# A change to a kernel

A Trainium2 kernel in Tile for eight cores. Each change is traced through the code before it is run; then its result is given, and at the end why.

## The inputs

From the reference program:

~~~python
kernel_name = 'mk_early_fusion_d1_tok_img256_r4_aef951'
~~~

The reference program's inputs, by name, type and shape, before any split over the cores:

~~~text
x: bfloat16 [4, 64, 56, 56]
txt: bfloat16 [4, 77, 64]
L0_tok_W1: bfloat16 [576, 64]
L0_tok_b1: bfloat16 [64]
L0_tok_W2: bfloat16 [64, 576]
L0_tok_b2: bfloat16 [576]
L0_tok_W3: bfloat16 [576, 64]
L0_tok_b3: bfloat16 [64]
L0_attn_W_Q: bfloat16 [64, 64]
L0_attn_W_V: bfloat16 [64, 64]
L0_attn_W_O: bfloat16 [64, 64]
L0_ffn_gate_w: bfloat16 [64, 8]
L0_ffn_gate_b: bfloat16 [8]
L0_ffn_W1: bfloat16 [8, 64, 128]
L0_ffn_b1: bfloat16 [8, 128]
L0_ffn_W2: bfloat16 [8, 128, 64]
L0_ffn_b2: bfloat16 [8, 64]
~~~

## The kernel

This version passes the check below. Parts that the changes do not touch are left out, as marked.

~~~python
import math
import numpy as np
import concourse.bass as bass
from concourse import mybir
# ... lines 5 to 10 stand in the diff
T = 3213
NI = 112
NT = 7
NP = NI + NT
NJ = 14
NC = NP * NJ
BOUNDS = [0, 401, 803, 1204, 1606, 2007, 2409, 2810, 3212, 3213]
W57 = 57
NS_SYNC = 7
# ... lines 20 to 25 left out
C_BB = C_BS + NJ
C_B2 = C_BB + NJ
C_HM = C_B2 + NJ
C_END = C_HM + 2
H_TRIG, H_PM, H_IV = 0, 1792, 1792 + 126
H_TRI = H_IV + 19 * NJ
H_END = H_TRI + 128
def input_shard_spec():
    b = ("core_a", "core_b")
    return {"x": (b, None, None, None), "txt": (b, None, None)}
# ... lines 36 to 43 left out
def _tables():
    cols = []
    for lev in range(3):
        bc = 2**lev
        bs = T // bc
        hf = bs // 2
# ... lines 50 to 58 left out
    st = np.array(BOUNDS[:-1])
    en = np.array(BOUNDS[1:])
    g9 = np.arange(9)
    pf, ph = [], []
    for half in range(2):
# ... lines 64 to 84 left out
        rsv = np.zeros((19, NJ, 9))
# ... lines 86 to 121 left out
    hm = np.stack([f[:, C_HM : C_HM + 2] for f in pf])
    return dict(
        pf=np.stack(pf).astype(np.float32),
        ph=np.stack(ph).astype(np.float16),
        hm=hm.astype(np.float32),
        eye=np.eye(128, dtype=np.float32),
    )
def _ns_schedule():
    l, cs = 2e-9, []
    for it in range(17):
# ... lines 132 to 138 left out
        cs.append((a, c))
    return cs
def kernel(tc, ins, outs):
    nc = tc.nc
    out = outs[0]
    tb = {k: nc.inline_tensor(v, name="c_" + k) for k, v in _tables().items()}
    pid = nc.partition_id()
    half = pid % 2
    with (
        tc.tile_pool(name="cst", bufs=1) as cst,
        tc.tile_pool(name="wk", bufs=1) as wk,
        tc.tile_pool(name="ch", bufs=2) as ch,
        tc.tile_pool(name="ps2", bufs=3, space=bass.MemoryType.PSUM) as ps2,
        tc.tile_pool(name="ps1", bufs=2, space=bass.MemoryType.PSUM) as ps1,
    ):
        def pbig(name):
            return ps2.tile([128, 2, 512], F32, name=name, tag="big")
        def pone(name, dt=F32):
            return ps1.tile([128, 512 if dt == F32 else 1024], dt, name=name, tag="one")
        V, G_, S_ = nc.vector, nc.gpsimd, nc.scalar
        mm = nc.tensor.matmul
        x = ins["x"]
# ... lines 161 to 167 stand in the diff
        halo = cst.tile([128, 1, 56], BF16, name="halo")
        for hp in range(2):
            nc.gpsimd.dma_start(out=halo[64 * hp : 64 * hp + 64], in_=x[0, :, bass.ds(28 - half, 1), :])
        hm = cst.tile([128, 2], F32, name="hm")
        nc.gpsimd.dma_start(out=hm[:], in_=tb["hm"][bass.ds(half, 1), :, :].rearrange("a p c -> (a p) c"))
        def load_pairs(eng, dst, src):
            s = src.rearrange("(c k) o -> c (k o)", k=9)
            eng.dma_start(out=dst[0:64].rearrange("p k o -> p (k o)"), in_=s)
            eng.dma_start(out=dst[64:128, 0:8].rearrange("p k o -> p (k o)"), in_=s[:, 64:576])
        w1s = cst.tile([128, 9, 64], BF16, name="w1s")
        load_pairs(nc.scalar, w1s, ins["L0_tok_W1"][:, :])
        w2 = cst.tile([64, 576], BF16, name="w2")
        nc.sync.dma_start(out=w2[:], in_=ins["L0_tok_W2"][:, :])
        b1 = cst.tile([64, 1], BF16, name="b1")
        nc.sync.dma_start(out=b1[:], in_=ins["L0_tok_b1"][:].rearrange("(c o) -> c o", o=1))
        b2r = cst.tile([128, 9], BF16, name="b2r")
        b2v = ins["L0_tok_b2"][:].rearrange("(c k) -> c k", k=9)
# ... lines 185 to 191 stand in the diff
        nc.sync.dma_start(out=txt[:], in_=ins["txt"][0, :, :])
        wv = cst.tile([64, 64], BF16, name="wv")
        nc.sync.dma_start(out=wv[:], in_=ins["L0_attn_W_V"][:, :])
        wo = cst.tile([64, 64], BF16, name="wo")
# ... lines 196 to 201 stand in the diff
        idb = cst.tile([128, 128], BF16, name="idb")
        V.tensor_copy(idb[:], idf[:])
        idh = cst.tile([128, 128], F16, name="idh")
        V.tensor_copy(idh[:], idf[:])
        id2 = cst.tile([64, 2, 64], F32, name="id2")
        G_.tensor_copy(id2[:], idf[0:64, 0:64].unsqueeze(1).to_broadcast([64, 2, 64]))
        NB = 1 + 31 * W57
        dbuf = cst.tile([128, NB], BF16, name="dbuf")
        ebuf = cst.tile([128, NB], BF16, name="ebuf")
# ... lines 211 to 213 left out
        G_.memset(ebuf[:, 0 : 29 * W57].rearrange("p (r c) -> p r c", c=W57)[:, :, 0:3], 0.0)
# ... lines 215 to 217 left out
        G_.tensor_copy(b2s[0:64], b2r[0:64])
        G_.tensor_copy(b2s[64:128, 0:8], b2r[64:128, 0:8])
        b3f = cst.tile([64, 1], F32, name="b3f")
        G_.tensor_copy(b3f[:], b3[:])
        def rows(buf, p0, r0, n, s):
# ... lines 223 to 233 stand in the diff
        CH = 7 * W57
        hT = cst.tile([64, NC + 2], F16, name="hT")
        hTj = hT[:, 0:NC].rearrange("p (j t) -> p j t", t=NP)
        def tok_h1(pr):
            n0 = pr * 2 * CH
            h1p = pbig("h1p")
            for cc in range(2):
                for m, (buf, off, K, tap) in enumerate(pairs):
                    o = off + n0 + cc * CH
                    mm(h1p[0:64, cc, 0:CH], lhsT=w1s[0:K, tap, :], rhs=buf[0:K, o : o + CH], start=(m == 0), stop=(m == 4))
            h1 = ch.tile([64, 2, CH], F16, name="h1")
            V.tensor_scalar(out=h1[:], in0=h1p[0:64, :, 0:CH], scalar1=b1f[:], scalar2=0.0, op0=ALU.add, op1=ALU.max)
            return h1
        def tok_rest(pr, h1):
            n0 = pr * 2 * CH
            hp = pbig("hp")
            def w3(m, ts):
                K, tap = pairs[m][2:]
                for cc in range(2):
                    mm(hp[0:64, cc, 0:CH], lhsT=w3s[0:K, tap, :], rhs=ts[0:K, cc * CH : (cc + 1) * CH], start=(m == 0), stop=(m == 4))
            prev = None
            for m, (buf, off, K, tap) in enumerate(pairs):
                sp = pbig("sp")
                for cc in range(2):
                    mm(sp[0:K, cc, 0:CH], lhsT=w2p[:, tap : tap + K // 64, :].rearrange("p k c -> p (k c)"), rhs=h1[:, cc, :], start=True, stop=True)
                if prev:
                    w3(*prev)
                s = ch.tile([128, 2 * CH], F16, name="s")
                S_.activation(out=s[0:K].rearrange("p (a c) -> p a c", a=2), in_=sp[0:K, :, 0:CH], func=ACT.Sigmoid, bias=b2s[0:K, tap : tap + 1])
                ts = ch.tile([128, 2 * CH], F16, name="ts")
                V.tensor_tensor(out=ts[0:K], in0=s[0:K], in1=buf[0:K, off + n0 : off + n0 + 2 * CH], op=ALU.mult)
                prev = (m, ts)
            w3(*prev)
            for cc in range(2):
                q = (pr * 2 + cc) * 28
                S_.activation(
                    out=hTj[:, :, q : q + 28].rearrange("p j (r u) -> p r u j", u=4),
                    in_=hp[0:64, cc, 0:CH].rearrange("p (r c) -> p r c", c=W57)[:, :, :56].rearrange("p r (u j) -> p r u j", j=NJ),
# ... lines 272 to 279 stand in the diff
        mm(m0[0:64, 0:64], lhsT=wq[:], rhs=wq[:], start=True, stop=True)
        rs_ = wk.tile([64, 1], F32, name="rs_")
        V.tensor_reduce(out=rs_[:], in_=m0[0:64, 0:64], axis=AX.X, op=ALU.add, apply_absolute_value=True)
        nc.tensor.transpose(m0[0:1, 64:128], rs_[:], idf[0:64, 0:64])
        r1 = wk.tile([1, 2], F32, name="r1")
        V.tensor_reduce(out=r1[:, 0:1], in_=m0[0:1, 64:128], axis=AX.X, op=ALU.max)
        V.reciprocal(r1[:, 1:2], r1[:, 0:1])
        ones1 = cst.tile([1, 128], F32, name="ones1")
        G_.memset(ones1[:], 1.0)
        mm(m0[0:64, 128:129], lhsT=ones1[:, 0:64], rhs=r1[:, 1:2], start=True, stop=True)
        alpha = wk.tile([64, 1], F32, name="alpha")
        V.tensor_copy(alpha[:], m0[0:64, 128:129])
        X = wk.tile([64, 64], F32, name="X", tag="X", bufs=2)
        V.tensor_scalar(out=X[:], in0=tA[0:64, 0:64], scalar1=alpha[:], scalar2=None, op0=ALU.mult)
# ... lines 294 to 306 stand in the diff
            NT_ = N[:, 0, :] if sym else N[:, 1, :]
# ... lines 308 to 315 stand in the diff
                V.scalar_tensor_tensor(out=Tt[:, 0:w], in0=N[:, 0:w], scalar=float(-c2 * a), in1=caI[:, 0:w], op0=ALU.mult, op1=ALU.add)
                n2 = pone("n2")
                mm(n2[0:64, 0:64], lhsT=NT_, rhs=N[:, 0, :], start=True, stop=True)
                if w == 2:
                    mm(n2[0:64, 64:128], lhsT=N[:, 0, :], rhs=NT_, start=True, stop=True)
                xp_ = n2
                xo = 128
            else:
                xp_ = pone("xp_")
                xo = 128
            if last:
                mm(xp_[0:64, xo : xo + 64], lhsT=X[:], rhs=NT_, start=True, stop=True)
            else:
                mm(xp_[0:64, xo : xo + 64], lhsT=NT_, rhs=X[:], start=True, stop=True)
            if it == NS_SYNC:
                mm(xp_[0:64, xo + 64 : xo + 128], lhsT=X[:], rhs=NT_, start=True, stop=True)
                XX = wk.tile([64, 2, 64], F32, name="XX")
                V.tensor_copy(XX[:].rearrange("p a c -> p (a c)"), xp_[0:64, xo : xo + 128])
                X = XX[:, 0, :]
                n2 = pone("n2")
                mm(n2[0:64, 0:64], lhsT=XX[:, 1, :], rhs=wqf[:], start=True, stop=True)
                mm(n2[0:64, 64:128], lhsT=wqf[:], rhs=XX[:, 1, :], start=True, stop=True)
                N = wk.tile([64, 2, 64], F32, name="N", tag="N", bufs=2)
                V.scalar_tensor_tensor(out=N[:].rearrange("p a c -> p (a c)"), in0=n2[0:64, 0:128], scalar=float(-c2), in1=caI[:].rearrange("p a c -> p (a c)"), op0=ALU.mult, op1=ALU.add)
                continue
            if not last:
                N = wk.tile([64, 2, 64], F32, name="N", tag="N", bufs=2)
                V.scalar_tensor_tensor(
                    out=N[:, 0:w].rearrange("p a c -> p (a c)"), in0=n2[0:64, 0 : 64 * w], scalar=float(c2 / c),
                    in1=Tt[:, 0:w].rearrange("p a c -> p (a c)"), op0=ALU.mult, op1=ALU.add,
                )
# ... lines 347 to 354 stand in the diff
        nc.gpsimd.dma_start(out=pf[:], in_=tb["pf"][bass.ds(half, 1), :, :].rearrange("a p c -> (a p) c"))
        fw1 = cst.tile([65, 8, 128], BF16, name="fw1")
        nc.gpsimd.dma_start(out=fw1[0:64], in_=ins["L0_ffn_W1"][:, :, :].rearrange("e d h -> d e h"))
        nc.gpsimd.dma_start(out=fw1[64:65], in_=ins["L0_ffn_b1"][:, :].rearrange("(o e) h -> o e h", o=1))
        fw2 = cst.tile([128, 8, 64], BF16, name="fw2")
        nc.gpsimd.dma_start(out=fw2[:], in_=ins["L0_ffn_W2"][:, :, :].rearrange("e h d -> h e d"))
        gw = cst.tile([65, 8], BF16, name="gw")
        nc.gpsimd.dma_start(out=gw[0:64], in_=ins["L0_ffn_gate_w"][:, :])
        nc.gpsimd.dma_start(out=gw[64:65], in_=ins["L0_ffn_gate_b"][:].rearrange("(o e) -> o e", o=1))
        fb2 = cst.tile([8, 64], BF16, name="fb2")
        nc.gpsimd.dma_start(out=fb2[:], in_=ins["L0_ffn_b2"][:, :])
        trig = ph[0:NP, 0:1792].rearrange("p (a j c) -> p a j c", a=2, c=64)
        opm = ph[0:NP, H_PM:H_IV].rearrange("p (j g) -> p j g", g=9)
        iv = ph[0:NP, H_IV:H_TRI].rearrange("p (j g) -> p j g", g=19)
# ... lines 369 to 453 stand in the diff
        stp = pone("stp")
        for jj in range(7):
            mm(stp[0:NP, 2 * NJ + jj : 3 * NJ : 7], lhsT=sqh[:, jj * NP : jj * NP + NP], rhs=o64[:], start=True, stop=True, skip_group_check=True)
        sqf = sqq[:].rearrange("p a c -> p (a c)")
        for j in range(NJ):
            mm(stp[0:NP, 2 * j : 2 * j + 2], lhsT=sqf[:, j * NP : j * NP + NP], rhs=blk[:], start=True, stop=True, skip_group_check=True)
# ... lines 460 to 497 stand in the diff
                mm(sgq[0:9, a * 128 : a * 128 + 128], lhsT=wi[:, j, a, :], rhs=rt[:, j, a].rearrange("p b c -> p (b c)"), start=(j == 0), stop=(j == NJ - 1))
        sgs = wk.tile([9, 2, 2, 64], F32, name="sgs")
        V.tensor_copy(sgs[:].rearrange("p a b c -> p (a b c)"), sgq[0:9, 0:256])
        V.tensor_tensor(out=payload[0:9, 0:128].rearrange("p (a c) -> p a c", a=2), in0=sgs[:, :, 0, :], in1=sgs[:, :, 1, :], op=ALU.add)
        slots = wk.tile([19, 8, 193], F32, name="slots")
        groups = [list(range(8))]
        with tc.collective(replica_groups=groups, shared_outs=[slots[:]], sems=1) as cc:
            (recv,) = cc.sems
            cc.remote_dma_broadcast_einops(slots[:], payload[:], remote_sem=recv, repeat="R p f -> S p R f")
            cc.wait_inc(recv, 16, acquire=[slots[:]])
        A = wk.tile([NP, NJ, 10], F32, name="A")
        dq = wk.tile([NP, NJ, 64], F32, name="dq")
        G_.tensor_tensor(out=dq[:], in0=qk[:, :, 0, :], in1=qk[:, :, 1, :], op=ALU.mult)
        dd = wk.tile([NP, NJ], F32, name="dd")
        V.tensor_reduce(out=dd[:], in_=dq[:], axis=AX.X, op=ALU.add)
        V.tensor_tensor(out=dd[:], in0=dd[:], in1=rqk[:, :, 0], op=ALU.mult)
        V.tensor_tensor(out=A[:, :, 9], in0=dd[:], in1=rqk[:, :, 1], op=ALU.mult)
        rps = pone("rps")
        for j in range(NJ):
            mm(rps[0:NP, 0:130].rearrange("p (a c) -> p a c", a=2), lhsT=tri, rhs=v[:, j, :].unsqueeze(1).to_broadcast([NP, 2, 65]), start=(j == 0), stop=False, skip_group_check=True)
        for j in range(7):
            mm(rps[0:NP, 65:130], lhsT=idh[0:NP, 0:NP], rhs=v[:, j, :], start=False, stop=(j == 6), skip_group_check=True)
        rsb = wk.tile([NP, 2, 65], F16, name="rsb")
        S_.copy(out=rsb[:].rearrange("p a c -> p (a c)"), in_=rps[0:NP, 0:130])
# ... lines 522 to 531 left out
        G_.tensor_scalar(out=o16[:], in0=pf[0:126, C_O126 : C_O126 + NP], scalar1=16.0, scalar2=None, op0=ALU.mult)
        tots = wk.tile([19, 193], F32, name="tots")
        pmv = slots[:].rearrange("p (b h) f -> p b h f", h=2)[:, bass.ds(pid // 2, 1)]
        V.tensor_tensor(out=tots[:].unsqueeze(1), in0=pmv[:, :, 0, :], in1=pmv[:, :, 1, :], op=ALU.add)
# ... lines 536 to 541 left out
        S_.copy(out=kT[:], in_=ftp[0:64, 16:25])
# ... lines 543 to 545 left out
        V.tensor_tensor(out=fbd[:], in0=fr[0:126, 0:9].unsqueeze(1).to_broadcast([126, NJ, 9]), in1=pf[0:126, C_B1 : C_B1 + NJ].unsqueeze(2).to_broadcast([126, NJ, 9]), op=ALU.mult)
        ft = pone("ft")
        mm(ft[0:NP, 0:126], lhsT=pf[0:126, C_O126 : C_O126 + NP], rhs=fbd[:].rearrange("p j g -> p (j g)"), start=True, stop=True)
        V.tensor_scalar(out=A[:, :, 0:9], in0=ft[0:NP, 0:126].rearrange("p (j g) -> p j g", g=9), scalar1=8.0, scalar2=None, op0=ALU.mult)
        sbp = pone("sbp")
        mm(sbp[0:126, 0:65], lhsT=pf[0:19, C_RSV : C_RSV + 126], rhs=tots[:, 128:193], start=True, stop=True)
        mm(sbp[0:126, 65:130], lhsT=pf[0:19, C_RB : C_RB + 126], rhs=tots[:, 128:193], start=True, stop=True)
        sbs = wk.tile([126, 2, 65], F32, name="sbs")
        S_.copy(out=sbs[:].rearrange("p a c -> p (a c)"), in_=sbp[0:126, 0:130])
        bdm = wk.tile([126, 2, NJ, 65], F16, name="bdm")
        for k, cc_ in ((1, C_BB), (0, C_BS)):
            G_.tensor_tensor(
                out=bdm[:, k], in0=sbs[:, k, :].unsqueeze(1).to_broadcast([126, NJ, 65]),
                in1=pf[0:126, cc_ : cc_ + NJ].unsqueeze(2).to_broadcast([126, NJ, 65]), op=ALU.mult,
            )
        for a in range(2):
            mm(Pp[0:NP, a, 0:455], lhsT=o16[:], rhs=bdm[:, 1, a * 7 : a * 7 + 7, :].rearrange("p j c -> p (j c)"), start=False, stop=True, skip_group_check=True)
        def bc10(t):
            return t.unsqueeze(2).to_broadcast([NP, NJ, 10])
# ... lines 565 to 567 left out
        dev = wk.tile([NP, NJ, 10], F32, name="dev")
        var = wk.tile([NP, NJ], F32, name="var")
        mx = wk.tile([NP, NJ], F32, name="mx")
        am = wk.tile([NP, NJ, 10], F32, name="am")
        V.tensor_tensor(out=w10[:], in0=A[:], in1=cn, op=ALU.mult)
        V.tensor_reduce(out=mean[:], in_=w10[:], axis=AX.X, op=ALU.add)
        V.tensor_tensor(out=dev[:], in0=A[:], in1=bc10(mean[:]), op=ALU.subtract)
        V.tensor_tensor(out=w10[:], in0=dev[:], in1=cn, op=ALU.mult)
# ... lines 576 to 592 stand in the diff
        V.reciprocal(Z[:], Z[:])
        V.tensor_tensor(out=Z[:], in0=Z[:], in1=pf[0:NP, C_IN : C_IN + NJ], op=ALU.mult)
        V.tensor_tensor(out=dev[:], in0=dev[:], in1=bc10(Z[:]), op=ALU.mult)
        D = wk.tile([NP, NJ, 9], F16, name="D")
        G_.memset(D[:], 0.0)
        V.tensor_tensor(out=D[:, :, 0:8], in0=dev[:, :, 0:8], in1=pfc(C_MF, 8), op=ALU.mult)
        pcw = wk.tile([NP, NJ, 9], F32, name="pcw")
        V.tensor_tensor(out=pcw[:], in0=dev[:, :, 0:9], in1=pfc(C_OH, 9), op=ALU.mult)
        pc = wk.tile([NP, NJ], F32, name="pc")
        V.tensor_reduce(out=pc[:], in_=pcw[:], axis=AX.X, op=ALU.add)
        dT = pone("dT", F16)
        nc.tensor.transpose(dT[0:126, 0:NP], D[:].rearrange("p j g -> p (j g)"), idh[0:NP, 0:NP])
        dTs = wk.tile([126, NP], F16, name="dTs")
        S_.copy(out=dTs[:], in_=dT[0:126, 0:NP])
        t1 = wk.tile([NP, NJ, 65], F16, name="t1")
        t2 = wk.tile([NP, NJ, 65], F16, name="t2")
        G_.tensor_tensor(out=t2[:], in0=v[:], in1=dev[:, :, 9:10].to_broadcast([NP, NJ, 65]), op=ALU.mult)
        x2 = wk.tile([NP, NJ, 64], F16, name="x2")
        sq = wk.tile([NP, NJ, 64], BF16, name="sq")
        s2 = wk.tile([NP, 2, NJ], F32, name="s2")
        r16 = wk.tile([NP, NJ], F16, name="r16")
        x2h = wk.tile([NP, NJ, 64], F16, name="x2h")
        x2T = wk.tile([65, NC], F16, name="x2T")
        G_.memset(x2T[64:65, :], 1.0)
        for a in range(2):
            js = slice(a * 7, a * 7 + 7)
            V.tensor_tensor(
                out=t1[:, js], in0=Pp[0:NP, a, 0:455].rearrange("p (j c) -> p j c", c=65),
                in1=pc[:, js].unsqueeze(2).to_broadcast([NP, 7, 65]), op=ALU.mult,
            )
        for a in range(2):
            js = slice(a * 7, a * 7 + 7)
            mm(yp[0:NP, a, 0:455], lhsT=dTs[:], rhs=bdm[:, 0, js, :].rearrange("p j c -> p (j c)"), start=False, stop=False, skip_group_check=True)
            mm(yp[0:NP, a, 0:455], lhsT=idh[0:NP, 0:NP], rhs=t1[:, js].rearrange("p j c -> p (j c)"), start=False, stop=False, skip_group_check=True)
            mm(yp[0:NP, a, 0:455], lhsT=idh[0:NP, 0:NP], rhs=t2[:, js].rearrange("p j c -> p (j c)"), start=False, stop=True, skip_group_check=True)
        def yv(a):
            return yp[0:NP, a, 0:455].rearrange("p (j c) -> p j c", c=65)
        for a in range(2):
            js = slice(a * 7, a * 7 + 7)
            m7 = wk.tile([NP, 7], F32, name="m7", bufs=2)
            V.tensor_copy(m7[:], yv(a)[:, :, 64])
# ... lines 634 to 641 stand in the diff
            xp = pone("xp", F16)
# ... lines 643 to 648 stand in the diff
        def bc8(t):
            return t.unsqueeze(2).to_broadcast([NP, NJ, 8])
        g0 = wk.tile([NP, NJ, 8], F32, name="g0")
        lgv = lg[0:NP, 0:112].rearrange("p (j e) -> p j e", e=8)
        gm = wk.tile([NP, NJ], F32, name="gm")
        V.tensor_reduce(out=gm[:], in_=lgv, axis=AX.X, op=ALU.max)
        V.tensor_tensor(out=g0[:], in0=lgv, in1=bc8(gm[:]), op=ALU.subtract)
# ... lines 656 to 662 stand in the diff
        V.tensor_tensor(out=g1[:], in0=g0[:], in1=bc8(gm[:]), op=ALU.is_ge)
        ge = wk.tile([NP, NJ, 8], F32, name="ge")
        V.tensor_scalar(out=ge[:], in0=th[:], scalar1=-1.0, scalar2=1.0, op0=ALU.mult, op1=ALU.add)
        V.reciprocal(ge[:], ge[:])
        V.scalar_tensor_tensor(out=ge[:], in0=th[:], scalar=1.0, in1=ge[:], op0=ALU.add, op1=ALU.mult)
        gz = wk.tile([NP, NJ], F32, name="gz")
        V.tensor_reduce(out=gz[:], in_=ge[:], axis=AX.X, op=ALU.add)
        V.reciprocal(gz[:], gz[:])
        V.tensor_tensor(out=g1[:], in0=g1[:], in1=ge[:], op=ALU.mult)
        cw = wk.tile([NP, NJ, 8], F32, name="cw")
        V.tensor_tensor(out=cw[:], in0=g1[:], in1=bc8(gz[:]), op=ALU.mult)
        cwh = wk.tile([NP, NJ, 8], F16, name="cwh")
        G_.tensor_copy(cwh[:], cw[:])
        cwTp = pone("cwTp", F16)
# ... lines 677 to 702 stand in the diff
            dst = yv(a)[:, jo : jo + nj, 0:64]
# ... lines 704 to 735 stand in the diff
~~~

## The check

Each version is built for the chip and then run in the instruction-level simulator with its race detector on. The run must end, and the outputs must be finite and agree with the reference within bounds. A version can fail by a data race, a semaphore race, a deadlock, NaN or inf, wrong values, a read of memory that it has not written, or a refusal by the build. The simulator fills memory that was never written with NaN and refuses most reads of bytes that still belong to an earlier tile. Tile gives a tile its slot at its first write; tiles of one tag take their slots in the order in which the code first writes them, while other ready work may be reordered; a deadlock over slots is found when the kernel is built.

## Change 1, to the kernel above

~~~diff
--- before.py
+++ after.py
@@ -5,6 +5,7 @@
 F32 = mybir.dt.float32
 F16 = mybir.dt.float16
 BF16 = mybir.dt.bfloat16
+I32 = mybir.dt.int32
 ACT = mybir.ActivationFunctionType
 ALU = mybir.AluOpType
 AX = mybir.AxisListType
@@ -161,7 +162,7 @@
         wq = cst.tile([64, 64], BF16, name="wq")
         nc.sync.dma_start(out=wq[:], in_=ins["L0_attn_W_Q"][:, :])
         idf = cst.tile([128, 128], F32, name="idf")
-        nc.gpsimd.dma_start(out=idf[:], in_=tb["eye"][:, :])
+        nc.sync.dma_start(out=idf[:], in_=tb["eye"][:, :])
         sm_x = cst.tile([128, 28, 56], BF16, name="sm_x")
         nc.scalar.dma_start(out=sm_x[0:64], in_=x[0, :, bass.ds(half * 28, 28), :])
         nc.sync.dma_start(out=sm_x[64:128], in_=x[0, :, bass.ds(half * 28, 28), :])
@@ -185,7 +186,7 @@
         nc.scalar.dma_start(out=b2r[0:64, :], in_=b2v)
         nc.sync.dma_start(out=b2r[64:128, 0:8], in_=b2v[:, 1:9])
         w3s = cst.tile([128, 9, 64], BF16, name="w3s")
-        load_pairs(nc.scalar, w3s, ins["L0_tok_W3"][:, :])
+        load_pairs(nc.sync, w3s, ins["L0_tok_W3"][:, :])
         b3 = cst.tile([64, 1], BF16, name="b3")
         nc.sync.dma_start(out=b3[:], in_=ins["L0_tok_b3"][:].rearrange("(c o) -> c o", o=1))
         txt = cst.tile([77, 64], BF16, name="txt")
@@ -196,6 +197,8 @@
         nc.sync.dma_start(out=wo[:], in_=ins["L0_attn_W_O"][:, :])
         warm = cst.tile([128, 512], BF16, name="warm")
         V.memset(warm[:], 0.0)
+        dum = cst.tile([128, 4], F32, name="dum")
+        S_.activation(out=dum[:, 0:1], in_=warm[:, 0:1], func=ACT.Sigmoid)
         wp = pone("wp")
         for _ in range(9):
             mm(wp[:], lhsT=warm[:, 0:128], rhs=warm[:], start=True, stop=True)
@@ -223,11 +226,11 @@
             a = 1 + r0 * W57 - s
             return buf[p0 : p0 + 64, a : a + n * W57].rearrange("p (r c) -> p r c", c=W57)[:, :, :56]
         V.tensor_copy(rows(dbuf, 0, 1, 28, 0), sm_x[0:64])
-        S_.copy(out=rows(ebuf, 0, 1, 28, 0), in_=sm_x[0:64])
+        V.tensor_copy(rows(ebuf, 0, 1, 28, 0), sm_x[0:64])
         V.tensor_copy(rows(dbuf, 64, 1, 28, 1), sm_x[64:128])
         V.tensor_copy(rows(ebuf, 64, 1, 28, 55), sm_x[64:128])
         for buf, p0, r, s, m in ((dbuf, 0, 0, 0, 0), (ebuf, 0, 0, 0, 0), (dbuf, 64, 0, 1, 0), (dbuf, 0, 29, 0, 1), (dbuf, 64, 29, 1, 1)):
-            G_.tensor_scalar(out=rows(buf, p0, r, 1, s), in0=halo[p0 : p0 + 64], scalar1=hm[p0 : p0 + 64, m : m + 1], scalar2=None, op0=ALU.mult)
+            V.tensor_scalar(out=rows(buf, p0, r, 1, s), in0=halo[p0 : p0 + 64], scalar1=hm[p0 : p0 + 64, m : m + 1], scalar2=None, op0=ALU.mult)
         pairs = [(dbuf, 0, 128, 0), (ebuf, 2, 128, 2), (dbuf, 58, 128, 4), (dbuf, 114, 128, 6), (dbuf, 116, 64, 8)]
         w2p = cst.tile([64, 9, 64], BF16, name="w2p")
         V.tensor_copy(w2p[:], w2[:].rearrange("p (c k) -> p k c", k=9))
@@ -272,8 +275,6 @@
                     func=ACT.Identity,
                     bias=b3f[:],
                 )
-        h1a = tok_h1(0)
-        h1b = tok_h1(1)
         tA = pone("tA", BF16)
         nc.tensor.transpose(tA[0:64, 0:64], wq[:], idb[0:64, 0:64])
         m0 = pone("m0")
@@ -294,13 +295,58 @@
         wqf = cst.tile([64, 64], F32, name="wqf")
         G_.tensor_copy(wqf[:], wq[:])
         cs = _ns_schedule()
-        caI = wk.tile([64, 2, 64], F32, name="caI", bufs=3)
+        cas = []
+        for i, (a, c) in enumerate(cs):
+            w = 1 if i <= NS_SYNC else 2
+            cas.append(wk.tile([64, w, 64], F32, name=f"caI{i}"))
+            G_.tensor_scalar(out=cas[i][:], in0=id2[:, 0:w], scalar1=float(c * a), scalar2=0.0, op0=ALU.mult, op1=ALU.add)
+        caI = cas[0]
         a, c = cs[0]
-        G_.tensor_scalar(out=caI[:], in0=id2[:], scalar1=float(c * a), scalar2=0.0, op0=ALU.mult, op1=ALU.add)
         N = wk.tile([64, 2, 64], F32, name="N", tag="N", bufs=2)
         nal = wk.tile([64, 1], F32, name="nal")
         V.tensor_scalar(out=nal[:], in0=alpha[:], scalar1=float(-c), scalar2=None, op0=ALU.mult)
         V.scalar_tensor_tensor(out=N[:, 0, :], in0=m0[0:64, 0:64], scalar=nal[:], in1=caI[:, 0, :], op0=ALU.mult, op1=ALU.add)
+        cen = cst.tile([64, 64], F32, name="cen")
+        G_.tensor_scalar(out=cen[:], in0=idf[0:64, 0:64], scalar1=1.0, scalar2=-1.0 / 64, op0=ALU.mult, op1=ALU.add)
+        cenh = cst.tile([64, 64], F16, name="cenh")
+        G_.tensor_copy(cenh[:], cen[:])
+        i65 = cst.tile([64, 65], F16, name="i65")
+        G_.memset(i65[:], 1.0 / 64)
+        G_.tensor_copy(i65[:, 0:64], idf[0:64, 0:64])
+        qkw = cst.tile([64, 128], BF16, name="qkw")
+        vw = cst.tile([64, 65], F16, name="vw")
+        woT_p = pone("woT_p", BF16)
+        nc.tensor.transpose(woT_p[0:64, 0:64], wo[:], idb[0:64, 0:64])
+        woT = cst.tile([64, 64], BF16, name="woT")
+        S_.copy(out=woT[:], in_=woT_p[0:64, 0:64])
+        mv_p = pone("mv_p")
+        mm(mv_p[0:64, 0:64], lhsT=wv[:], rhs=woT[:], start=True, stop=True)
+        mv = wk.tile([64, 65], F32, name="mv")
+        S_.copy(out=mv[:, 0:64], in_=mv_p[0:64, 0:64])
+        V.tensor_reduce(out=mv[:, 64:65], in_=mv[:, 0:64], axis=AX.X, op=ALU.add)
+        V.tensor_scalar(out=mv[:, 64:65], in0=mv[:, 64:65], scalar1=1.0 / 64, scalar2=None, op0=ALU.mult)
+        mvc = pone("mvc")
+        mm(mvc[0:64, 0:65], lhsT=cen[:], rhs=mv[:], start=True, stop=True)
+        mm(mvc[0:64, 128:192], lhsT=cen[:], rhs=wqf[:], start=True, stop=True)
+        S_.copy(out=vw[:], in_=mvc[0:64, 0:65])
+        S_.copy(out=qkw[:, 0:64], in_=mvc[0:64, 128:192])
+        tx = pone("tx", BF16)
+        nc.tensor.transpose(tx[0:64, 0:77], txt[:], idb[0:77, 0:77])
+        G_.memset(hTj[:, :, NI:NP], 0.0)
+        G_.memset(hT[:, NC : NC + 2], 0.0)
+        V.tensor_scalar(
+            out=hTj[:, 0:11, NI:NP],
+            in0=tx[0:64, 0:77].rearrange("p (t j) -> p j t", j=11),
+            scalar1=hm[0:64, 0:1], scalar2=None, op0=ALU.mult,
+        )
+        eps = cst.tile([128, 1], F32, name="eps")
+        G_.memset(eps[:], 1e-5)
+        blk = cst.tile([128, 2], BF16, name="blk")
+        G_.memset(blk[:], 0.0)
+        G_.memset(blk[0:64, 0:1], 1.0)
+        G_.memset(blk[64:128, 1:2], 1.0)
+        o64 = cst.tile([128, 2], BF16, name="o64")
+        G_.tensor_scalar(out=o64[:], in0=blk[:], scalar1=1.0 / 64, scalar2=0.0, op0=ALU.mult, op1=ALU.add)
         for it in range(17):
             a, c = cs[it]
             sym = it <= NS_SYNC
@@ -308,8 +354,7 @@
             last = it == 16
             if not last:
                 a2, c2 = cs[it + 1]
-                caI = wk.tile([64, 2, 64], F32, name="caI", bufs=3)
-                G_.tensor_scalar(out=caI[:], in0=id2[:], scalar1=float(c2 * a2), scalar2=0.0, op0=ALU.mult, op1=ALU.add)
+                caI = cas[it + 1]
             w = 1 if it + 1 <= NS_SYNC else 2
             if not last and it != NS_SYNC:
                 Tt = wk.tile([64, 2, 64], F32, name="Tt", bufs=2)
@@ -347,8 +392,9 @@
             X = wk.tile([64, 64], F32, name="X", tag="X", bufs=2)
             V.tensor_copy(X[:], xp_[0:64, xo : xo + 64])
         wkT = X
-        tok_rest(0, h1a)
-        tok_rest(1, h1b)
+        pk = pone("pk")
+        mm(pk[0:64, 0:64], lhsT=cen[:], rhs=wkT[:], start=True, stop=True)
+        S_.copy(out=qkw[:, 64:128], in_=pk[0:64, 0:64])
         ph = cst.tile([128, H_END], F16, name="ph")
         nc.gpsimd.dma_start(out=ph[:], in_=tb["ph"][bass.ds(half, 1), :, :].rearrange("a p c -> (a p) c"))
         pf = cst.tile([128, C_END], F32, name="pf")
@@ -369,85 +415,53 @@
         tri = ph[0:NP, H_TRI : H_TRI + NP]
         def pfc(c0, w):
             return pf[0:NP, c0 : c0 + NJ * w].rearrange("p (j g) -> p j g", g=w)
-        cen = cst.tile([64, 64], F32, name="cen")
-        G_.tensor_scalar(out=cen[:], in0=idf[0:64, 0:64], scalar1=1.0, scalar2=-1.0 / 64, op0=ALU.mult, op1=ALU.add)
-        cenh = cst.tile([64, 64], F16, name="cenh")
-        G_.tensor_copy(cenh[:], cen[:])
-        i65 = cst.tile([64, 65], F16, name="i65")
-        G_.memset(i65[:], 1.0 / 64)
-        G_.tensor_copy(i65[:, 0:64], idf[0:64, 0:64])
-        qkw = cst.tile([64, 128], BF16, name="qkw")
-        vw = cst.tile([64, 65], F16, name="vw")
-        woT_p = pone("woT_p", BF16)
-        nc.tensor.transpose(woT_p[0:64, 0:64], wo[:], idb[0:64, 0:64])
-        woT = cst.tile([64, 64], BF16, name="woT")
-        S_.copy(out=woT[:], in_=woT_p[0:64, 0:64])
-        mv_p = pone("mv_p")
-        mm(mv_p[0:64, 0:64], lhsT=wv[:], rhs=woT[:], start=True, stop=True)
-        mv = wk.tile([64, 65], F32, name="mv")
-        S_.copy(out=mv[:, 0:64], in_=mv_p[0:64, 0:64])
-        V.tensor_reduce(out=mv[:, 64:65], in_=mv[:, 0:64], axis=AX.X, op=ALU.add)
-        V.tensor_scalar(out=mv[:, 64:65], in0=mv[:, 64:65], scalar1=1.0 / 64, scalar2=None, op0=ALU.mult)
-        mvc = pone("mvc")
-        mm(mvc[0:64, 0:65], lhsT=cen[:], rhs=mv[:], start=True, stop=True)
-        mm(mvc[0:64, 128:192], lhsT=cen[:], rhs=wqf[:], start=True, stop=True)
-        S_.copy(out=vw[:], in_=mvc[0:64, 0:65])
-        S_.copy(out=qkw[:, 0:64], in_=mvc[0:64, 128:192])
-        pk = pone("pk")
-        mm(pk[0:64, 0:64], lhsT=cen[:], rhs=wkT[:], start=True, stop=True)
-        S_.copy(out=qkw[:, 64:128], in_=pk[0:64, 0:64])
-        rep8 = cst.tile([8, NJ, 8], BF16, name="rep8")
-        G_.tensor_copy(rep8[:], idb[0:8, 0:8].unsqueeze(1).to_broadcast([8, NJ, 8]))
-        b2p = pone("b2p")
-        mm(b2p[0:112, 0:64], lhsT=rep8[:].rearrange("p j e -> p (j e)"), rhs=fb2[:], start=True, stop=True)
-        b2sb = wk.tile([112, 64], F32, name="b2sb")
-        S_.copy(out=b2sb[:], in_=b2p[0:112, 0:64])
-        b2bd = cst.tile([112, NJ, 64], F16, name="b2bd")
-        G_.tensor_tensor(
-            out=b2bd[:],
-            in0=b2sb[:].unsqueeze(1).to_broadcast([112, NJ, 64]),
-            in1=pf[0:112, C_B2 : C_B2 + NJ].unsqueeze(2).to_broadcast([112, NJ, 64]),
-            op=ALU.mult,
-        )
-        tx = pone("tx", BF16)
-        nc.tensor.transpose(tx[0:64, 0:77], txt[:], idb[0:77, 0:77])
-        G_.memset(hTj[:, :, NI:NP], 0.0)
-        G_.memset(hT[:, NC : NC + 2], 0.0)
-        V.tensor_scalar(
-            out=hTj[:, 0:11, NI:NP],
-            in0=tx[0:64, 0:77].rearrange("p (t j) -> p j t", j=11),
-            scalar1=hm[0:64, 0:1], scalar2=None, op0=ALU.mult,
-        )
-        pw = cst.tile([128, 2], F32, name="pw")
-        G_.memset(pw[:, 0:1], 0.5)
-        G_.memset(pw[:, 1:2], -0.5)
-        blk = cst.tile([128, 2], BF16, name="blk")
-        G_.memset(blk[:], 0.0)
-        G_.memset(blk[0:64, 0:1], 1.0)
-        G_.memset(blk[64:128, 1:2], 1.0)
-        o64 = cst.tile([128, 2], BF16, name="o64")
-        G_.tensor_scalar(out=o64[:], in0=blk[:], scalar1=1.0 / 64, scalar2=0.0, op0=ALU.mult, op1=ALU.add)
+        h1a = tok_h1(0)
+        h1b = tok_h1(1)
+        tok_rest(0, h1a)
+        tok_rest(1, h1b)
+        def rsqrt(xin, shape, name):
+            y = wk.tile(shape, F32, name=name + "y")
+            t = wk.tile(shape, F32, name=name + "t")
+            yi = y[:].bitcast(I32)
+            V.tensor_scalar(out=yi, in0=xin.bitcast(I32), scalar1=1, scalar2=None, op0=ALU.logical_shift_right)
+            V.tensor_scalar(out=yi, in0=yi, scalar1=-1, scalar2=0x5F3759DF, op0=ALU.mult, op1=ALU.add)
+            for _ in range(2):
+                V.tensor_tensor(out=t[:], in0=y[:], in1=y[:], op=ALU.mult)
+                V.scalar_tensor_tensor(out=t[:], in0=t[:], scalar=-0.5, in1=xin, op0=ALU.mult, op1=ALU.mult)
+                V.scalar_tensor_tensor(out=y[:], in0=t[:], scalar=1.5, in1=y[:], op0=ALU.add, op1=ALU.mult)
+            return y
         HC = NC // 2
-        hcp = pbig("hcp")
-        for a in range(2):
-            for k, (c0, n) in enumerate(((0, 417), (417, 416))):
-                mm(hcp[64 * a : 64 * a + 64, k, 0:417], lhsT=cenh[:], rhs=hT[:, a * HC + c0 : a * HC + c0 + 417], start=True, stop=True)
+        qk = wk.tile([NP, NJ, 2, 64], BF16, name="qk")
+        rt = wk.tile([NP, NJ, 2, 2, 64], BF16, name="rt")
         sqh = wk.tile([128, 834], BF16, name="sqh")
-        S_.activation(out=sqh[:].rearrange("p (k c) -> p k c", k=2), in_=hcp[:, :, 0:417], func=ACT.Square)
         sqq = wk.tile([128, 4, 417], BF16, name="sqq")
-        for a in range(2):
+        def token_qk(a):
+            qq = pbig("qq")
+            for k, (ja, n) in enumerate(((a * 7, 4), (a * 7 + 4, 3))):
+                for jj in range(n):
+                    mm(qq[0:NP, k, jj * 128 : jj * 128 + 128], lhsT=hTj[:, ja + jj, :], rhs=qkw[:], start=True, stop=True, skip_group_check=True)
+                S_.copy(out=qk[:, ja : ja + n].rearrange("p j a c -> p (j a c)"), in_=qq[0:NP, k, 0 : n * 128])
+            js = slice(a * 7, a * 7 + 7)
+            def tb4(k, lo, n):
+                return trig[:, k, js, lo : lo + n].unsqueeze(2).to_broadcast([NP, 7, 2, n])
+            V.tensor_tensor(out=rt[:, js, :, 0, :], in0=qk[:, js], in1=tb4(0, 0, 64), op=ALU.mult)
+            V.tensor_tensor(out=rt[:, js, :, 1, 0:32], in0=qk[:, js, :, 32:64], in1=tb4(1, 0, 32), op=ALU.mult)
+            G_.tensor_tensor(out=rt[:, js, :, 1, 32:64], in0=qk[:, js, :, 0:32], in1=tb4(1, 32, 32), op=ALU.mult)
+        def squares(a):
             qp = pbig("qp")
             for k in range(2):
                 c0 = (2 * a + k) * 417
                 mm(qp[:, k, 0:417], lhsT=qkw[:], rhs=hT[:, c0 : c0 + 417], start=True, stop=True)
             S_.activation(out=sqq[:, 2 * a : 2 * a + 2, :], in_=qp[:, :, 0:417], func=ACT.Square)
-        qk = wk.tile([NP, NJ, 2, 64], BF16, name="qk")
-        for a, (j0, nj) in enumerate(((0, 4), (7, 4))):
-            qq = pbig("qq")
-            for k, (ja, n) in enumerate(((a * 7, 4), (a * 7 + 4, 3))):
-                for jj in range(n):
-                    mm(qq[0:NP, k, jj * 128 : jj * 128 + 128], lhsT=hTj[:, ja + jj, :], rhs=qkw[:], start=True, stop=True, skip_group_check=True)
-                S_.copy(out=qk[:, ja : ja + n].rearrange("p j a c -> p (j a c)"), in_=qq[0:NP, k, 0 : n * 128])
+        token_qk(0)
+        hcp = pbig("hcp")
+        for a in range(2):
+            for k, (c0, n) in enumerate(((0, 417), (417, 416))):
+                mm(hcp[64 * a : 64 * a + 64, k, 0:417], lhsT=cenh[:], rhs=hT[:, a * HC + c0 : a * HC + c0 + 417], start=True, stop=True)
+        S_.activation(out=sqh[:].rearrange("p (k c) -> p k c", k=2), in_=hcp[:, :, 0:417], func=ACT.Square)
+        squares(0)
+        squares(1)
+        token_qk(1)
         vp = pbig("vp")
         for j in range(NJ):
             mm(vp[0:NP, j // 7, (j % 7) * 65 : (j % 7) * 65 + 65], lhsT=hTj[:, j, :], rhs=vw[:], start=True, stop=True, skip_group_check=True)
@@ -460,38 +474,34 @@
         st = wk.tile([NP, 3 * NJ], F32, name="st")
         V.tensor_copy(st[:, 0 : 2 * NJ], stp[0:NP, 0 : 2 * NJ])
         V.tensor_scalar(out=st[:, 2 * NJ :], in0=stp[0:NP, 2 * NJ : 3 * NJ], scalar1=1e-5, scalar2=None, op0=ALU.add)
-        G_.tensor_tensor(out=st[:], in0=st[:], in1=pw[0:NP, 0:1].to_broadcast([NP, 3 * NJ]), op=ALU.pow)
-        V.scalar_tensor_tensor(
-            out=st[:, 0 : 2 * NJ].rearrange("p (j a) -> p j a", a=2),
-            in0=st[:, 2 * NJ :].unsqueeze(2).to_broadcast([NP, NJ, 2]), scalar=1e-8,
-            in1=st[:, 0 : 2 * NJ].rearrange("p (j a) -> p j a", a=2), op0=ALU.mult, op1=ALU.add,
-        )
-        rr = wk.tile([NP, 3 * NJ], F32, name="rr")
-        V.reciprocal(rr[:], st[:])
-        rqk = rr[:, 0 : 2 * NJ].rearrange("p (j a) -> p j a", a=2)
-        rstd = rr[:, 2 * NJ :]
-        wi = wk.tile([NP, NJ, 2, 9], BF16, name="wi")
-        V.tensor_tensor(
-            out=wi[:], in0=opm.unsqueeze(2).to_broadcast([NP, NJ, 2, 9]),
-            in1=rqk.unsqueeze(3).to_broadcast([NP, NJ, 2, 9]), op=ALU.mult,
-        )
+        S_.activation(out=dum[0:NP, 1:2], in_=st[:, 0:1], func=ACT.Exp, scale=0.0)
+        r = rsqrt(st[:], [NP, 3 * NJ], "rst")
+        rstd = r[:, 2 * NJ :]
         v = wk.tile([NP, NJ, 65], F16, name="v")
         V.tensor_tensor(
             out=v[:].rearrange("p (a j) c -> p a j c", a=2), in0=vp[0:NP, :, 0:455].rearrange("p a (j c) -> p a j c", c=65),
             in1=rstd.unsqueeze(2).to_broadcast([NP, NJ, 65]).rearrange("p (a j) c -> p a j c", a=2), op=ALU.mult,
         )
-        rt = wk.tile([NP, NJ, 2, 2, 64], BF16, name="rt")
-        def tb4(k, lo, n):
-            return trig[:, k, :, lo : lo + n].unsqueeze(2).to_broadcast([NP, NJ, 2, n])
-        V.tensor_tensor(out=rt[:, :, :, 0, :], in0=qk[:], in1=tb4(0, 0, 64), op=ALU.mult)
-        V.tensor_tensor(out=rt[:, :, :, 1, 0:32], in0=qk[:, :, :, 32:64], in1=tb4(1, 0, 32), op=ALU.mult)
-        V.tensor_tensor(out=rt[:, :, :, 1, 32:64], in0=qk[:, :, :, 0:32], in1=tb4(1, 32, 32), op=ALU.mult)
+        nn = wk.tile([NP, 3 * NJ], F32, name="nn")
+        V.tensor_tensor(out=nn[:], in0=st[:], in1=r[:], op=ALU.mult)
+        n3 = wk.tile([NP, NJ, 2], F32, name="n3")
+        V.scalar_tensor_tensor(
+            out=n3[:], in0=nn[:, 2 * NJ :].unsqueeze(2).to_broadcast([NP, NJ, 2]), scalar=1e-8,
+            in1=nn[:, 0 : 2 * NJ].rearrange("p (j a) -> p j a", a=2), op0=ALU.mult, op1=ALU.add,
+        )
+        rqk = wk.tile([NP, NJ, 2], F32, name="rqk")
+        V.reciprocal(rqk[:], n3[:])
+        wi = wk.tile([NP, NJ, 2, 9], BF16, name="wi")
+        V.tensor_tensor(
+            out=wi[:], in0=opm.unsqueeze(2).to_broadcast([NP, NJ, 2, 9]),
+            in1=rqk[:].unsqueeze(3).to_broadcast([NP, NJ, 2, 9]), op=ALU.mult,
+        )
         payload = wk.tile([19, 193], F32, name="payload")
         G_.memset(payload[:, 0:128], 0.0)
         sg = pone("sg")
         for j in range(NJ):
             mm(sg[0:19, 0:65], lhsT=iv[:, j, :], rhs=v[:, j, :], start=(j == 0), stop=(j == NJ - 1))
-        V.tensor_copy(payload[:, 128:193], sg[0:19, 0:65])
+        S_.copy(out=payload[:, 128:193], in_=sg[0:19, 0:65])
         sgq = pone("sgq")
         for a in range(2):
             for j in range(NJ):
@@ -576,17 +586,13 @@
         V.tensor_tensor(out=w10[:], in0=w10[:], in1=dev[:], op=ALU.mult)
         V.tensor_reduce(out=var[:], in_=w10[:], axis=AX.X, op=ALU.add)
         V.tensor_tensor(out=var[:], in0=var[:], in1=pf[0:NP, C_EP : C_EP + NJ], op=ALU.max)
-        G_.tensor_tensor(out=var[:], in0=var[:], in1=pw[0:NP, 1:2].to_broadcast([NP, NJ]), op=ALU.pow)
+        rs = rsqrt(var[:], [NP, NJ], "rsv")
         V.tensor_tensor(out=am[:], in0=A[:], in1=pfc(C_MK, 10), op=ALU.add)
         V.tensor_reduce(out=mx[:], in_=am[:], axis=AX.X, op=ALU.max)
         V.tensor_tensor(out=am[:], in0=am[:], in1=bc10(mx[:]), op=ALU.subtract)
-        V.tensor_tensor(out=am[:], in0=am[:], in1=bc10(var[:]), op=ALU.mult)
-        sg_ = wk.tile([NP, NJ, 10], F32, name="sg_")
-        S_.activation(out=sg_[:], in_=am[:], func=ACT.Sigmoid)
-        om = wk.tile([NP, NJ, 10], F32, name="om")
-        V.tensor_scalar(out=om[:], in0=sg_[:], scalar1=-1.0, scalar2=1.0, op0=ALU.mult, op1=ALU.add)
-        V.reciprocal(om[:], om[:])
-        V.tensor_tensor(out=dev[:], in0=om[:], in1=sg_[:], op=ALU.mult)
+        V.tensor_tensor(out=am[:], in0=am[:], in1=bc10(rs[:]), op=ALU.mult)
+        S_.activation(out=dev[:], in_=am[:], func=ACT.Exp)
+        S_.activation(out=dum[0:NP, 2:3], in_=dev[:, 0, 0:1], func=ACT.Sqrt)
         V.tensor_tensor(out=w10[:], in0=dev[:], in1=cn, op=ALU.mult)
         Z = wk.tile([NP, NJ], F32, name="Z")
         V.tensor_reduce(out=Z[:], in_=w10[:], axis=AX.X, op=ALU.add)
@@ -634,8 +640,10 @@
             V.tensor_tensor(out=x2[:, js], in0=yv(a)[:, :, 0:64], in1=m7[:].unsqueeze(2).to_broadcast([NP, 7, 64]), op=ALU.subtract)
             S_.activation(out=sq[:, js], in_=x2[:, js], func=ACT.Square, scale=0.125)
             V.tensor_reduce(out=s2[:, 0, js], in_=sq[:, js], axis=AX.X, op=ALU.add)
-            G_.tensor_scalar(out=s2[:, 1, js], in0=s2[:, 0, js], scalar1=1e-5, scalar2=None, op0=ALU.add)
-            G_.tensor_tensor(out=r16[:, js], in0=s2[:, 1, js], in1=pw[0:NP, 1:2].to_broadcast([NP, 7]), op=ALU.pow)
+        S_.activation(out=s2[:, 1, :], in_=s2[:, 0, :], func=ACT.Sqrt, bias=eps[0:NP])
+        S_.activation(out=dum[0:NP, 3:4], in_=s2[:, 1, 0:1], func=ACT.Gelu)
+        V.reciprocal(s2[:, 0, :], s2[:, 1, :])
+        V.tensor_copy(r16[:], s2[:, 0, :])
         for a in range(2):
             js = slice(a * 7, a * 7 + 7)
             V.tensor_tensor(out=x2h[:, js], in0=x2[:, js], in1=r16[:, js].unsqueeze(2).to_broadcast([NP, 7, 64]), op=ALU.mult)
@@ -643,6 +651,19 @@
             for jj in range(7):
                 nc.tensor.transpose(xp[0:64, jj * 120 : jj * 120 + NP], x2h[:, a * 7 + jj, :], idh[0:NP, 0:NP])
             S_.copy(out=x2T[0:64, a * 833 : a * 833 + 833].rearrange("p (j t) -> p j t", t=NP), in_=xp[0:64, 0:840].rearrange("p (j t) -> p j t", t=120)[:, :, 0:NP])
+        rep8 = cst.tile([8, NJ, 8], BF16, name="rep8")
+        G_.tensor_copy(rep8[:], idb[0:8, 0:8].unsqueeze(1).to_broadcast([8, NJ, 8]))
+        b2p = pone("b2p")
+        mm(b2p[0:112, 0:64], lhsT=rep8[:].rearrange("p j e -> p (j e)"), rhs=fb2[:], start=True, stop=True)
+        b2sb = wk.tile([112, 64], F32, name="b2sb")
+        S_.copy(out=b2sb[:], in_=b2p[0:112, 0:64])
+        b2bd = cst.tile([112, NJ, 64], F16, name="b2bd")
+        G_.tensor_tensor(
+            out=b2bd[:],
+            in0=b2sb[:].unsqueeze(1).to_broadcast([112, NJ, 64]),
+            in1=pf[0:112, C_B2 : C_B2 + NJ].unsqueeze(2).to_broadcast([112, NJ, 64]),
+            op=ALU.mult,
+        )
         lg = pone("lg")
         for j in range(NJ):
             mm(lg[0:NP, j * 8 : j * 8 + 8], lhsT=x2T[:, j * NP : j * NP + NP], rhs=gw[:], start=True, stop=True, skip_group_check=True)
@@ -656,7 +677,6 @@
         th = wk.tile([NP, NJ, 8], F32, name="th")
         S_.activation(out=th[:], in_=g0[:], func=ACT.Tanh, scale=0.5)
         g1 = wk.tile([NP, NJ, 8], F32, name="g1")
-        V.scalar_tensor_tensor(out=g1[:], in0=g0[:], scalar=0.0, in1=g0[:], op0=ALU.is_ge, op1=ALU.add)
         V.tensor_scalar(out=g1[:], in0=g0[:], scalar1=0.0, scalar2=-1e30, op0=ALU.is_ge, op1=ALU.mult)
         V.tensor_tensor(out=g1[:], in0=g1[:], in1=g0[:], op=ALU.add)
         V.tensor_reduce(out=gm[:], in_=g1[:], axis=AX.X, op=ALU.max)
@@ -677,26 +697,24 @@
         nc.tensor.transpose(cwTp[0:112, 0:NP], cwh[:].rearrange("p j e -> p (j e)"), idh[0:NP, 0:NP])
         cwT = wk.tile([112, NP], F16, name="cwT")
         V.tensor_copy(cwT[:], cwTp[0:112, 0:NP])
-        grp = [(0, 4), (4, 3), (7, 4), (11, 3)]
+        grp = [(0, 4), (4, 3), (7, 3), (10, 4)]
         GT = [wk.tile([128, 8, nj * NP], F16, name=f"G{i}") for i, (_, nj) in enumerate(grp)]
-        osb = wk.tile([NP, 2, 448], BF16, name="osb")
+        osb = wk.tile([NP, NJ, 64], BF16, name="osb")
         sy = wk.tile([NP, NJ, 8, 64], F16, name="sy")
-        def ffn1(gi):
+        def up_gelu(gi, e2):
             j0, nj = grp[gi]
             n = nj * NP
-            for e2 in range(4):
-                up = pbig("up")
-                for k in range(2):
-                    mm(up[:, k, 0:n], lhsT=fw1[:, 2 * e2 + k, :], rhs=x2T[:, j0 * NP : j0 * NP + n], start=True, stop=True)
-                S_.activation(out=GT[gi][:, 2 * e2 : 2 * e2 + 2, :], in_=up[:, :, 0:n], func=ACT.Gelu)
-        def ffn2(gi):
-            j0, nj = grp[gi]
-            for jj in range(nj):
-                j = j0 + jj
-                yy = pone("yy")
-                for e in range(8):
-                    mm(yy[0:NP, e * 64 : e * 64 + 64], lhsT=GT[gi][:, e, jj * NP : (jj + 1) * NP], rhs=fw2[:, e, :], start=True, stop=True, skip_group_check=True)
-                V.tensor_tensor(out=sy[:, j], in0=yy[0:NP].rearrange("p (e c) -> p e c", c=64), in1=cw[:, j, :].unsqueeze(2).to_broadcast([NP, 8, 64]), op=ALU.mult)
+            up = pbig("up")
+            for k in range(2):
+                mm(up[:, k, 0:n], lhsT=fw1[:, 2 * e2 + k, :], rhs=x2T[:, j0 * NP : j0 * NP + n], start=True, stop=True)
+            S_.activation(out=GT[gi][:, 2 * e2 : 2 * e2 + 2, :], in_=up[:, :, 0:n], func=ACT.Gelu)
+        def down(j):
+            gi = max(i for i in range(4) if grp[i][0] <= j)
+            jj = j - grp[gi][0]
+            yy = pone("yy")
+            for e in range(8):
+                mm(yy[0:NP, e * 64 : e * 64 + 64], lhsT=GT[gi][:, e, jj * NP : (jj + 1) * NP], rhs=fw2[:, e, :], start=True, stop=True, skip_group_check=True)
+            V.tensor_tensor(out=sy[:, j], in0=yy[0:NP].rearrange("p (e c) -> p e c", c=64), in1=cw[:, j, :].unsqueeze(2).to_broadcast([NP, 8, 64]), op=ALU.mult)
         def red(gi):
             j0, nj = grp[gi]
             a, jo = j0 // 7, j0 % 7
@@ -704,32 +722,41 @@
             mm(dst, lhsT=cwT[:], rhs=b2bd[:, j0 : j0 + nj, :], start=False, stop=False, skip_group_check=True)
             for e in range(8):
                 mm(dst, lhsT=idh[0:NP, 0:NP], rhs=sy[:, j0 : j0 + nj, e, :], start=False, stop=(e == 7), skip_group_check=True)
-        every = wk.tile([NP, 2, 8, 448], BF16, name="every")
-        def send(a):
-            V.tensor_copy(osb[:, a, :].rearrange("p (j c) -> p j c", c=64), yv(a)[:, :, 0:64])
-            with tc.collective(replica_groups=groups, shared_outs=[every[:, a]], sems=1) as cc:
+            V.tensor_copy(osb[:, j0 : j0 + nj], dst)
+        def send(i, j0, j1):
+            n = (j1 - j0) * 64
+            every = wk.tile([NP, 8, n], BF16, name=f"every{i}")
+            src = osb[:, j0:j1].rearrange("p j c -> p (j c)")
+            with tc.collective(replica_groups=groups, shared_outs=[every[:]], sems=1) as cc:
                 (recv,) = cc.sems
-                cc.remote_dma_broadcast_einops(every[:, a], osb[:, a], remote_sem=recv, repeat="R p f -> S p R f")
-                cc.wait_inc(recv, 16, acquire=[every[:, a]])
-            ev = every[:, a].rearrange("p (b h) f -> p b h f", h=2)
+                cc.remote_dma_broadcast_einops(every[:], src, remote_sem=recv, repeat="R p f -> S p R f")
+                cc.wait_inc(recv, 16, acquire=[every[:]])
+            ev = every[:].rearrange("p (b h) f -> p b h f", h=2)
             for hf in range(2):
                 o = out[:, 1568 * hf : 1568 * hf + 1568, :].rearrange("b (p j) c -> p b (j c)", j=NJ)
-                eng = nc.sync if hf else nc.scalar
-                eng.dma_start(out=o[:, :, a * 448 : a * 448 + 448], in_=ev[0:NI, :, hf, :])
+                eng = nc.sync if hf or i == 0 else nc.scalar
+                eng.dma_start(out=o[:, :, j0 * 64 : j1 * 64], in_=ev[0:NI, :, hf, :])
             o = out[:, 3136:3213, :].rearrange("b (p j) c -> p b (j c)", j=11)
-            n = 448 if a == 0 else 256
-            nc.sync.dma_start(out=o[:, :, a * 448 : a * 448 + n], in_=ev[NI:NP, :, 1, 0:n])
-        ffn1(0)
-        ffn1(1)
-        ffn2(0)
-        ffn1(2)
+            n = (min(j1, 11) - j0) * 64
+            nc.gpsimd.dma_start(out=o[:, :, j0 * 64 : j0 * 64 + n], in_=ev[NI:NP, :, 1, 0:n])
+        for e2 in range(4):
+            up_gelu(0, e2)
+        for e2 in range(4):
+            up_gelu(1, e2)
+            down(e2)
         red(0)
-        ffn2(1)
+        for e2 in range(3):
+            up_gelu(2, e2)
+            down(4 + e2)
         red(1)
-        send(0)
-        ffn1(3)
-        ffn2(2)
+        up_gelu(2, 3)
+        for e2 in range(3):
+            up_gelu(3, e2)
+            down(7 + e2)
         red(2)
-        ffn2(3)
+        up_gelu(3, 3)
+        send(0, 0, 10)
+        for j in range(10, 14):
+            down(j)
         red(3)
-        send(1)
+        send(1, 10, 14)
~~~

### Trace

1. Hunks in order.
 - `I32` is added.
 - `idf` and `w3s` loads move to the sync queue.
 - `dum` [128,4] and a dummy Sigmoid are added.
 - `ebuf` copy and halo multiplies move to Vector.
 - `tok_h1` calls move after the Newton-Schulz loop.
 - `caI` (3 slots) becomes 17 tiles `cas`.
 - Weight preparation (`cen`, `qkw`, `vw`, `tx`, `blk`, `o64`) moves before the loop, and `eps` is added there. `pk` stays after it.
 - `pw` is dropped, and `rsqrt` by bit trick is added.
 - `token_qk`/`squares` split the q/k work and build `rt` per half, partly on GpSimd.
 - `st` roots use `rsqrt`; `nn`, `n3`, `rqk` are new tiles.
 - `var` uses `rsqrt`; softmax uses Exp.
 - The norm uses Sqrt and reciprocal.
 - `b2bd` moves late, and a dead `g1` write is dropped.
 - `grp`, `osb`, `every` and the FFN order change; sends cover j 0..10 and 10..14.

2. Loads and early copies. `idf` is still written before `idb`/`idh`. `rows(ebuf, 0, 1, 28, 0)` has the same destination. Halo input and scalar start at the same partition p0, 0 or 64, as does the output, so the quadrant hazard for Vector inputs does not arise. `dum[:, 0:1]` reads `warm`, which `V.memset` wrote just before.

3. `cas`: is each width right? i=0..7 has w=1, i=8..16 has w=2.
 - First trip it=0: `caI = cas[1]`, w=1, and `caI[:, 0:w]` fits.
 - it=6: `cas[7]`, w=1.
 - it=7 (`NS_SYNC`): `cas[8]`, w=2, and `caI[:].rearrange(...)` gives 128 columns, matching `n2[0:64, 0:128]`.
 - it=15: `cas[16]`, w=2. it=16 is last and reads none.
 The initial N uses `caI[:, 0, :]` of `cas[0]`. Bytes: 8·256 + 9·512 = 6656 against 1536 before, about 5 KiB more per partition. The full total cannot be formed from the printed lines.

4. Tag "one" with two slots. `tA` is last read by `X`, `m0` by the first `N`. Both reads stand before `woT_p`. Then `woT_p`, `mv_p`, `mvc`, `tx`, and in the loop `n2`/`xp_`, are each consumed before a third is needed. `pk` follows the last `xp_`. No cycle is visible. In `ch`, `h1a` and `h1b` take the two `h1` slots, as its bufs=2 allows.

5. Late FFN. `grp` is (0,4),(4,3),(7,3),(10,4).
 - `down(7)` picks gi=2, after `up_gelu(2, 3)`.
 - `down(10)` picks gi=3, after `up_gelu(3, 3)`.
 - `red(3)` has a=1, jo=3, columns 3..7 of the second bank, disjoint from `red(2)`.
 - `send(0, 0, 10)` has n=640; the text piece is min(10,11)·64=640. `send(1, 10, 14)` has n=256; text is 64.
 - `every` totals 10240+4096 bytes, as much as before.
 - The Vector copy of `dst` and later matmuls on that bank are ordered by Tile's same-bank tracking.

6. Operands of `rsqrt`. The shift runs on int32 views. The next line, `op0=ALU.mult, op1=ALU.add` on int32, is arithmetic. The Trainium skill's page "VectorE: DVE Perf Modes" says such operands are converted to fp32 and exact only below 2^24. The result near 1.6e9 is therefore rounded to a multiple of 128 or less, a relative change around 1e-5 in y, which the Newton steps absorb. For an ordinary positive input, two steps take a few percent error to about 5e-6. Ordinary inputs are fine.

7. Which inputs are not ordinary? `st[:, 0 : 2 * NJ]` is a bare `V.tensor_copy` from `stp`. Only `st[:, 2 * NJ :]` gets `scalar1=1e-5`. Can the bare part be exactly zero? `G_.memset(hTj[:, :, NI:NP], 0.0)` zeroes t=112..118 for all j. The text write covers only `hTj[:, 0:11, NI:NP]`. The activation in `tok_rest` writes `q : q + 28` with q=0,28,56,84, so up to 111. Thus j=11..13, t=112..118 stays zero on every core.
 For these tokens, column j·119+t of hT, `squares` gives `qkw`ᵀ·0 = 0, the Square is 0, and `mm(stp[0:NP, 2 * j : 2 * j + 2], lhsT=sqf[...], rhs=blk[:])` gives 0. So `st` is exactly 0 at partitions 112..118, columns 22..27. On cores where the `hm` text mask is 0, more tokens join; that mask's table is left out and is not needed.

8. Run `rsqrt` on 0.
 - Shift: 0. Then 0·(-1)+0x5F3759DF, rounded to 0x5F375A00 or thereabouts: exponent field 190, mantissa 1.432, so y = 1.432·2^63 ≈ 1.321e19.
 - Trip 1: t = y·y ≈ 1.745e38, below the fp32 maximum 3.403e38. t·(-0.5)·0 = -0. y = 1.5·1.321e19 ≈ 1.982e19.
 - Trip 2: t = y·y ≈ 3.927e38, above 3.403e38, so +inf. Then inf·(-0.5) = -inf, and times `xin` = 0 is NaN. y = (NaN+1.5)·y = NaN.
 The page on VectorE gives FP32 internal compute, so nothing wider saves the square.

9. Does a mask remove it? `nn = st * r` is 0·NaN = NaN. `n3` adds to it: NaN. `V.reciprocal(rqk[:], n3[:])` is NaN. `wi` multiplies `opm` by `rqk`; even a zero in `opm` leaves NaN. The matmul into `sgq` contracts `wi[:, j, a, :]` over 119 partitions, including 112..118, for j=11..13, so all of `sgq[0:9, ...]` becomes NaN and goes into `payload` and to every core. The earlier code took a power 0.5 of zero, giving 0, then added 1e-8 times the deviation before the reciprocal, so it was finite.

10. Other `rsqrt` use: `var` is first held by `op=ALU.max` with `C_EP`, a table left out. This does not matter to the finding. The Sqrt norm has `bias=eps[0:NP]`, written by `G_.memset(eps[:], 1e-5)`, and is safe. The Exp input is `am` minus its row maximum, so it does not overflow.

11. Weighing. Steps 2 to 5 show no refusal, race or cycle in printed lines; a refusal over the int32 views or space remains slightly possible. The zero rows of step 7 are certain on every core and schedule, and step 8 turns them into inf then NaN, spread by step 9. The forecast is a NaN, first met in the second Newton trip on `st`.

Verdict before the run: it produces NaN or inf (chance of passing: 4 in 100).

### Result

The version produced NaN or inf.

~~~text
concourse.bass_interp.WorkerFailure: Worker process crashed during simulation: 1 (exit code 1), 2 (exit code 1), 3 (exit code 1), 4 (exit code 1), 5 (exit code 1), 6 (exit code 1), 7 (exit code 1), 8 (exit code 1)
Worker 1 raised bass_rust.NonfiniteError: rstt_670 has 196 nonfinite elements, 3.9215686274509802%
(The other workers' errors are in this exception's `raised`, and on stderr.)
~~~

## Trying a fix

Steps 7 and 8 found this. `rstt_670` is the `t` of `rsqrt(st[:], [NP, 3 * NJ], "rst")`: 119·42 = 4998 elements. Worker 1's 196 are 7 text partitions times 28 bare columns, 3.92 percent. The bare columns need a small positive floor before the first square.

~~~diff
--- before.py
+++ after.py
@@ -473,5 +473,5 @@
             mm(stp[0:NP, 2 * j : 2 * j + 2], lhsT=sqf[:, j * NP : j * NP + NP], rhs=blk[:], start=True, stop=True, skip_group_check=True)
         st = wk.tile([NP, 3 * NJ], F32, name="st")
-        V.tensor_copy(st[:, 0 : 2 * NJ], stp[0:NP, 0 : 2 * NJ])
+        V.tensor_scalar(out=st[:, 0 : 2 * NJ], in0=stp[0:NP, 0 : 2 * NJ], scalar1=1e-30, scalar2=None, op0=ALU.max)
         V.tensor_scalar(out=st[:, 2 * NJ :], in0=stp[0:NP, 2 * NJ : 3 * NJ], scalar1=1e-5, scalar2=None, op0=ALU.add)
         S_.activation(out=dum[0:NP, 1:2], in_=st[:, 0:1], func=ACT.Exp, scale=0.0)
~~~

At 1e-30 the root estimate is near 1e15 and its square near 1e30, well inside fp32. `nn` is then 1e-15, far below the 3e-11 that `n3` adds, so `rqk` matches the earlier kernel's. No tile, wait or byte is added. The `var` use rests on the left-out `C_EP`, likely positive, since the old power of -0.5 needed that. The remaining risk is a fault hidden later, in the softmax, the sends or the tolerances. Chance of passing: 84 in 100.

The patched version passed the check.

The pass confirms that a floor under the bare sums of `st` cures the fault; the patched version was not run on a chip. It adds no order and gives up only the exact zero, keeping `rsqrt` and the rest of the change. The forecast's positive `C_EP` is a guess at a left-out table: a printed line floors `var` with `C_EP`, but the floor's value is not printed, and the pass shows only that this check's input met no failure there.

## Why change 1 failed

The Newton step in `rsqrt` squares its estimate before it multiplies by the input, and at an input of exactly zero each step multiplies the estimate by 1.5 as long as the square stays finite; here the square overflows in the second step, and infinity times zero is NaN. This follows from the order of operations in `rsqrt` and from fp32's range.

The passing kernel took `ALU.pow` with 0.5, giving 0, then added 1e-8 times the deviation before the reciprocal.

A chip would be harmed as well: the VectorE page gives fp32 compute, and the code carries the NaN through `rqk`, `wi` and `sgq` into `payload`.

The trace in hindsight. Steps 7 and 8 decided it: the exact zeros, then the overflow of the second square. Step 7's zeros for `hTj` groups 11 to 13 hold on every core; its remark that a zero text mask adds more is borne out by the count in the message. The result settles the doubt of step 11: the build accepted the int32 views and the space. Step 7 left the mask table open and step 10 left `C_EP` open, both on left-out lines; neither carried the finding. Step 6 puts the integer result near 1.6e9, which is the constant and the result at zero; for an ordinary input near one it is near 1.06e9, rounded to a multiple of 64, so the step's conclusion stands. The patched version's pass bears out steps 2 to 5 for this check, as no race, deadlock or refusal appeared behind the NaN.

To carry over. When a power or square root is replaced by a bit-trick reciprocal root with Newton steps, run it by hand on an input of exactly zero, and look for padded or masked tokens that supply that zero without an epsilon.
